# A change to a kernel

A Trainium2 kernel in raw Bass. Each change is traced through the code before it is run; then its result is given, and at the end why.

## The inputs

The reference program's inputs, by name, type and shape:

~~~text
x: float32 [6250, 256]
src: int32 [200000]
dst: int32 [200000]
L0_gnn_W_qkv: float32 [256, 768]
L0_gnn_W_o: float32 [256, 256]
L0_gnn_ln1_g: float32 [256]
L0_gnn_ln1_b: float32 [256]
L0_gnn_W_i: float32 [256, 1024]
L0_gnn_W_out2: float32 [1024, 256]
L0_gnn_ln2_g: float32 [256]
L0_gnn_ln2_b: float32 [256]
L0_ffn_sW1: float32 [256, 256]
L0_ffn_sb1: float32 [256]
L0_ffn_sW2: float32 [256, 128]
L0_ffn_sb2: float32 [128]
L0_ffn_sW3: float32 [128, 256]
L0_ffn_sb3: float32 [256]
L0_ffn_eW1: float32 [4, 256, 128]
L0_ffn_eb1: float32 [4, 128]
L0_ffn_eW2: float32 [4, 128, 64]
L0_ffn_eb2: float32 [4, 64]
L0_ffn_eW3: float32 [4, 64, 256]
L0_ffn_eb3: float32 [4, 256]
L0_ffn_gW: float32 [256, 4]
L0_ffn_gb: float32 [4]
~~~

## The kernel

This version passes the check below. Parts that the changes do not touch are left out, as marked.

~~~python
import concourse.bass as bass
from concourse import mybir
from contextlib import ExitStack
F32, BF16, I32 = mybir.dt.float32, mybir.dt.bfloat16, mybir.dt.int32
ALU, ACT, AX = mybir.AluOpType, mybir.ActivationFunctionType, mybir.AxisListType
class Shape:
    def __init__(s, nodes, edges, dim, heads):
        s.P = 128
        s.V, s.E, s.D, s.H = nodes, edges, dim, heads
        s.HD = dim // heads
        s.BLK = -(-nodes // s.P)
        s.TAIL = nodes - (s.BLK - 1) * s.P
        s.G = 8
        s.EC = -(-edges // s.P)
# ... lines 15 to 22 stand in the diff
        s.ROWS = s.RT * s.P
        s.SLOTS = s.ROWS * s.SL
        s.NT = 2
        s.TN = max(n for n in range(1, s.P + 1) if nodes % (s.NT * n) == 0)
        s.NOWHERE = 1.0e6
        s.NEG = -1.0e30
        s.EMPTY = -1.0e20
def build_prepare(nc, S, K, x, src, dst, w_qkv):
    P, D = S.P, S.D
    with ExitStack() as ctx:
        def sb(name, shape, dt):
            return ctx.enter_context(nc.sbuf_tensor(f"prep_{name}", shape, dt))
        def pb(name, shape, dt):
            return ctx.enter_context(nc.psum_tensor(f"prep_{name}", shape, dt))
        def sem(name):
            return K.stack.enter_context(nc.semaphore(f"prep_{name}"))
        src_i = sb("src_i", [P, S.EC], I32)
        part_i = sb("part_i", [P, S.EC], I32)
        w_sb = sb("w_qkv", [P, 2, 3 * D], F32)
        xt = sb("xt", [P, 2, D], F32)
        stats = sb("stats", [P, 2, 6], F32)
        mv = sb("mv", [P, 2, 2], F32)
        std = sb("std", [P, 2, 1], F32)
        rstd = sb("rstd", [P, 2, 1], F32)
        eps = sb("eps", [P, 1], F32)
        ht = sb("ht", [P, 2, D], F32)
        hT = sb("hT", [P, 2, 2, P], F32)
        qkv = sb("qkv", [P, 2, 3 * D], F32)
        hi1 = sb("hi1", [P, 2, S.G, S.BLK], BF16)
        lo1 = sb("lo1", [P, 2, S.G, P], BF16)
        empty_slots = sb("empty_slots", [P, S.SLOTS // P], I32)
        zero_marks = sb("zero_marks", [P, S.RT], F32)
        hT_ps = pb("hT_ps", [P, 2, P], F32)
        kv_ps = pb("kv_ps", [P, 2 * D], F32)
        q_ps = pb("q_ps", [P, D], F32)
        deg_ps = pb("deg_ps", [S.BLK, P], F32)
        src_in, dst_in, w_in = sem("src_in"), sem("dst_in"), sem("w_in")
        x_in = [sem("x_in0"), sem("x_in1")]
        const, filled, tables = sem("const"), sem("filled"), sem("tables")
        lohi = sem("lohi")
        bn, mvd, sq, rs, hn = sem("bn"), sem("mvd"), sem("sq"), sem("rs"), sem("hn")
# ... lines 64 to 79 left out
        def _(sp):
# ... lines 81 to 95 left out
            def step(t, b, n, first):
                if not first:
                    sp.wait_ge(hn, t - 1)
                    sp.sem_inc(turns_sp, 1)
                sp.dma_start(xt[0:n, b, :], x[bass.ds(t * P, n), :]).then_inc(x_in[b], 16)
# ... lines 101 to 104 left out
        def _(pool):
# ... lines 106 to 111 left out
            nc.gpsimd.memset(K.before[:], 1.0).then_inc(const, 1)
# ... lines 113 to 117 left out
            nc.gpsimd.affine_select(out=K.before[:], in_=K.before[:], compare_op=ALU.is_gt, fill=0.0, base=0,
# ... lines 119 to 123 left out
            nc.gpsimd.tensor_copy(K.before_b[:], K.before[:]).then_inc(const, 1)
# ... lines 125 to 127 left out
        def _(dve):
# ... lines 129 to 136 left out
            nc.vector.tensor_scalar(K.pad[:], src_i[:], float(S.V), S.NOWHERE, ALU.is_ge, ALU.mult).then_inc(lohi, 1)
# ... lines 138 to 141 left out
            def step(t, b, n, first):
# ... lines 143 to 147 left out
                for j in range(GPT):
                    g = GPT * t + j
                    if not (first and b == 0 and j < 2):
                        dve.wait_ge(counted, g - 1)
                    nc.vector.tensor_tensor(
                        hi1[:, j % 2], K.iota_b[:, 0:S.BLK].unsqueeze(1).to_broadcast([P, S.G, S.BLK]),
                        K.hi[:, bass.ds(g * S.G, S.G)].unsqueeze(2).to_broadcast([P, S.G, S.BLK]),
                        ALU.is_equal).then_inc(hi_ok, 1)
                    nc.vector.tensor_tensor(
                        lo1[:, j % 2], K.iota_b[:].unsqueeze(1).to_broadcast([P, S.G, P]),
                        K.lo[:, bass.ds(g * S.G, S.G)].unsqueeze(2).to_broadcast([P, S.G, P]),
                        ALU.is_equal).then_inc(lo_ok, 1)
                    if j == 1:
# ... lines 161 to 163 left out
                        if not first:
                            dve.wait_ge(stored[b], (t - b) * 24)
                            dve.wait_ge(tr, t - 1)
                        nc.vector.tensor_scalar(ht[0:n, b, :], xt[0:n, b, :], mv[0:n, b, 0:1], rstd[0:n, b, :],
                                                ALU.subtract, ALU.mult).then_inc(hn, 1)
                dve.wait_ge(mm, t + 1)
                if not first:
# ... lines 171 to 176 left out
        def _(act):
            act.wait_ge(const, 12)
            def step(t, b, n, first):
# ... lines 180 to 182 left out
                nc.scalar.activation(hT[:, b, :, 0:n], hT_ps[:, :, 0:n], ACT.Copy).then_inc(hTd, 1)
                act.wait_ge(mm, t + 1)
                if not first:
                    act.wait_ge(stored[b], (t - b) * 24)
                nc.scalar.activation(qkv[0:n, b, 0:D], q_ps[0:n, :], ACT.Copy,
                                     scale=float(S.HD) ** -0.5).then_inc(qd, 1)
                rows = bass.ds(t * P, n)
# ... lines 190 to 198 left out
        def _(pe):
# ... lines 200 to 202 left out
            def step(t, b, n, first):
                for j in range(GPT):
# ... lines 205 to 207 left out
                    last_group = not first and isinstance(t, int) and j == GPT - 1
                    for c in range(S.G):
                        last = nc.tensor.matmul(deg_ps[:], hi1[:, j % 2, c, :], lo1[:, j % 2, c, :],
                                                start=(first and b == 0 and j == 0 and c == 0),
                                                stop=(last_group and c == S.G - 1), skip_group_check=True)
                    last.then_inc(counted, 1)
                    if j == 2:
                        pe.wait_ge(hn, t + 1)
                        if not (first and b == 0):
# ... lines 217 to 222 left out
                if not (first and b == 0):
# ... lines 224 to 233 left out
def build_rows(nc, S, K):
    P = S.P
    with ExitStack() as ctx:
        def sb(name, shape, dt):
            return ctx.enter_context(nc.sbuf_tensor(f"rows_{name}", shape, dt))
        def pb(name, shape, dt):
            return ctx.enter_context(nc.psum_tensor(f"rows_{name}", shape, dt))
# ... lines 241 to 254 left out
        base_ps = pb("base_ps", [P, 1], F32)
        target_ps = pb("target_ps", [P, S.BLK], F32)
        base2_ps = pb("base2_ps", [P, 1], F32)
# ... lines 258 to 261 left out
        def _(dve):
# ... lines 263 to 268 left out
            then(nc.vector.tensor_single_scalar(di[:], K.degree[:], float(S.SL - 1), ALU.add))
            then(nc.vector.tensor_single_scalar(di[:], di[:], 3, ALU.arith_shift_right))
            then(nc.vector.tensor_single_scalar(rows[:], di[:], 1.0, ALU.max))
            then(nc.vector.tensor_tensor(rows[:], rows[:], K.is_node[:], ALU.mult))
            then(nc.vector.tensor_tensor_scan(upto[:], ones[0:S.BLK, 0:P], rows[:], 0.0, ALU.mult, ALU.add))
# ... lines 274 to 278 left out
            then(nc.vector.tensor_single_scalar(K.pointer[:, 1, S.G, :], start[:], float(S.SL), ALU.mult))
            then(nc.vector.tensor_scalar(target[:], K.is_node[:], -S.NOWHERE, S.NOWHERE, ALU.mult, ALU.add))
# ... lines 281 to 284 left out
            then(nc.vector.tensor_tensor_scan(cum[:], ones[:], mark[:], 0.0, ALU.mult, ALU.add))
            nc.vector.tensor_single_scalar(flag[:], mark[:], S.NEG, ALU.mult).then_inc(e, 1)
# ... lines 287 to 289 left out
        @block.tensor
        def _(pe):
            pe.wait_ge(e, 1)
            nc.tensor.matmul(base_ps[0:S.BLK, :], K.before[0:S.BLK, 0:S.BLK], upto[:, P - 1:P],
                             start=True, stop=True).then_inc(pm, 1)
            pe.wait_ge(e, 2)
            nc.tensor.transpose(target_ps[:], target[:], K.ident[0:S.BLK, 0:S.BLK]).then_inc(pm, 1)
            pe.wait_ge(e, 4)
            nc.tensor.matmul(base2_ps[:], K.before[:], cum[:, S.RT - 1:S.RT], start=True, stop=True).then_inc(pm, 1)
        @block.gpsimd
        def _(pool):
            pool.wait_ge(e, 3)
            pool.wait_ge(d, 1)
            for c in range(S.BLK):
                pool.indirect_dma_start(
                    out=K.mark_table, out_offset=bass.IndirectOffsetOnAxis(ap=target_i[:, c:c + 1], axis=0),
                    in_=ones[:, 0:1], in_offset=None, bounds_check=S.ROWS - 1, oob_is_err=False).then_inc(sc, 16)
            pool.wait_ge(sc, 16 * S.BLK)
        @block.sync
        def _(sp):
            sp.wait_ge(sc, 16 * S.BLK)
            sp.dma_start(mark[:], K.mark_table.rearrange("(p c) o -> p (c o)", p=P)).then_inc(ld, 16)
            sp.wait_ge(e, 4)
            sp.dma_start(K.flag_table[0:S.ROWS].rearrange("(p c) -> p c", p=P), flag[:]).then_inc(st, 16)
            sp.dma_start(K.flag_table[S.ROWS:S.ROWS + 1].rearrange("(p c) -> p c", p=1),
                         flag[0:1, 0:1]).then_inc(st, 16)
            sp.wait_ge(e, 5)
            sp.dma_start(K.node_table.rearrange("(p c) -> p c", p=P), node[:]).then_inc(st, 16)
            sp.wait_ge(st, 48)
def build_slots(nc, S, K):
    P, G, HALF = S.P, S.G, S.G // 2
    with ExitStack() as ctx:
        def sb(name, shape, dt):
            return ctx.enter_context(nc.sbuf_tensor(f"slots_{name}", shape, dt))
        def pb(name, shape, dt):
            return ctx.enter_context(nc.psum_tensor(f"slots_{name}", shape, dt))
        def sem(name):
            return K.stack.enter_context(nc.semaphore(f"slots_{name}"))
        hi1 = sb("hi1", [P, 2, G, S.BLK], BF16)
        lo1 = sb("lo1", [P, 2, G, P], BF16)
# ... lines 330 to 336 stand in the diff
        hiT_ps = [pb(f"hiT_ps{h}", [S.BLK, HALF, P], BF16) for h in range(2)]
        same_ps = [pb(f"same_ps{h}", [P, HALF, P], F32) for h in range(2)]
        run_ps = [pb(f"run_ps{h}", [S.BLK, HALF, P], F32) for h in range(2)]
        at_ps = [pb(f"at_ps{h}", [P, HALF, P], F32) for h in range(2)]
        onehots = sem("onehots")
        turned = sem("turned")
        hiT_ok = sem("hiT_ok")
        grams = sem("grams")
        runs = sem("runs")
        masked = sem("masked")
        moved = sem("moved")
        looked = sem("looked")
        picks = sem("picks")
        slots = sem("slots")
        dsts = sem("dsts")
        scattered = [sem("scattered0"), sem("scattered1")]
        turns, turns_pe = sem("turns"), sem("turns_pe")
        block = ctx.enter_context(nc.Block())
        def groups(engine, step):
            step(0, 0, True)
            step(1, 1, True)
            with engine.Fori(1, S.GROUPS // 2) as i:
                step(2 * i, 0, False)
                step(2 * i + 1, 1, False)
        @block.vector
        def _(dve):
            def one_hots(g, b, first, col):
                if not first:
                    dve.wait_ge(looked, 2 * g - 2)
                nc.vector.tensor_tensor(
                    hi1[:, b], K.iota_b[:, 0:S.BLK].unsqueeze(1).to_broadcast([P, G, S.BLK]),
                    K.hi[:, col].unsqueeze(2).to_broadcast([P, G, S.BLK]), ALU.is_equal).then_inc(onehots, 1)
                nc.vector.tensor_tensor(
                    lo1[:, b], K.iota_b[:].unsqueeze(1).to_broadcast([P, G, P]),
                    K.lo[:, col].unsqueeze(2).to_broadcast([P, G, P]), ALU.is_equal).then_inc(onehots, 1)
# ... lines 372 to 384 stand in the diff
                    if not first or (b and h):
                        dve.wait_ge(looked, 2 * g - 2 + h)
                    before = K.pointer[:, b, HALF, :] if h else K.pointer[:, 1 - b, G, :]
# ... lines 388 to 401 stand in the diff
                if not first:
                    dve.wait_ge(scattered[b], (g - b) * 8 * G)
                nc.vector.tensor_tensor(slot_i[:, b, :], slot_f[:, b, :], K.pad[:, bass.ds(g * G, G)],
                                        ALU.add).then_inc(slots, 1)
            groups(dve, step)
        @block.tensor
        def _(pe):
            def ahead(g, b, first):
                pe.wait_ge(onehots, 2 * g + 2)
                for h in range(2):
                    if not first:
                        pe.wait_ge(hiT_ok, 4 * g - 2 + 2 * h)
                    pe.sem_inc(turns_pe, 1)
                    for c in range(HALF):
                        last = nc.tensor.transpose(hiT_ps[h][:, c, :], hi1[:, b, h * HALF + c, :], K.ident_b[:])
                    last.then_inc(turned, 1)
                for h in range(2):
                    if not first:
                        pe.wait_ge(moved, 2 * g - 1 + h)
                    for c in range(HALF):
                        for k in range(c + 1):
                            last = nc.tensor.matmul(run_ps[h][:, c, :], hi1[:, b, h * HALF + k, :],
                                                    lo1[:, b, h * HALF + k, :], start=k == 0, stop=k == c)
                    last.then_inc(runs, 1)
                for h in range(2):
                    pe.wait_ge(hiT_ok, 4 * g + 2 + 2 * h)
                    if not first:
                        pe.wait_ge(masked, 2 * g - 1 + h)
                    for c in range(HALF):
                        v = hiT_b[:, h * HALF + c, :]
                        last = nc.tensor.matmul(same_ps[h][:, c, :], v, v, start=True, stop=True)
# ... lines 433 to 440 stand in the diff
                        k = h * HALF + c
                        pointer = K.pointer[:, b, k, :] if k else K.pointer[:, 1 - b, G, :]
                        nc.tensor.matmul(at_ps[h][:, c, :], hiT_f[:, k, :], pointer, start=True, stop=False)
                        last = nc.tensor.matmul(at_ps[h][:, c, :], same[:, k, :], lo1[:, b, k, :],
                                                start=False, stop=True)
                    last.then_inc(looked, 1)
            ahead(0, 0, True)
            look(0, 0, True)
            ahead(1, 1, False)
            look(1, 1, True)
            with pe.Fori(1, S.GROUPS // 2) as i:
                ahead(2 * i, 0, False)
                look(2 * i, 0, False)
                ahead(2 * i + 1, 1, False)
                look(2 * i + 1, 1, False)
        @block.scalar
        def _(act):
            def step(g, b, first):
                for h in range(2):
                    part = slice(h * HALF, (h + 1) * HALF)
                    act.wait_ge(turned, 2 * g + h + 1)
                    if not (first and b == 0):
                        act.wait_ge(looked, 2 * g - 1 + h)
                    nc.scalar.activation(hiT_b[:, part, :], hiT_ps[h][:], ACT.Copy).then_inc(hiT_ok, 1)
                    nc.scalar.activation(hiT_f[:, part, :], hiT_ps[h][:], ACT.Copy).then_inc(hiT_ok, 1)
                if not first:
                    act.wait_ge(scattered[b], (g - b) * 8 * G)
                nc.scalar.activation(dst_s[:, b, :], K.dst_i[:, bass.ds(g * G, G)], ACT.Copy).then_inc(dsts, 1)
            groups(act, step)
        @block.gpsimd
        def _(pool):
            def step(g, b, first):
                pool.wait_ge(slots, g + 1)
                pool.wait_ge(dsts, g + 1)
                pool.sem_inc(turns, 1)
                for c in range(G):
                    pool.indirect_dma_start(
                        out=K.slot_table, out_offset=bass.IndirectOffsetOnAxis(ap=slot_i[:, b, c:c + 1], axis=0),
                        in_=dst_s[:, b, c:c + 1], in_offset=None, bounds_check=S.SLOTS - 1,
                        oob_is_err=False).then_inc(scattered[b], 16)
            groups(pool, step)
            pool.wait_ge(scattered[0], 8 * G * S.GROUPS)
            pool.wait_ge(scattered[1], 8 * G * S.GROUPS)
def build_attention(nc, S, K):
    P, D, H, SL, NB, MB, T = S.P, S.D, S.H, S.SL, S.NB, S.MB, S.RT
    GATHERS = 16 * (SL + 1)
    with ExitStack() as ctx:
        def sb(name, shape, dt):
            return ctx.enter_context(nc.sbuf_tensor(f"att_{name}", shape, dt))
        def pb(name, shape, dt):
            return ctx.enter_context(nc.psum_tensor(f"att_{name}", shape, dt))
        def sem(name):
            return K.stack.enter_context(nc.semaphore(f"att_{name}"))
        idx = sb("idx", [P, MB, SL], I32)
        node = sb("node", [P, MB], I32)
        first_node = sb("first_node", [P, MB], I32)
        flags = sb("flags", [H, MB, P + 1], F32)
# ... lines 498 to 504 stand in the diff
        raw = sb("raw", [P, SL, H], F32)
        score = sb("score", [P, NB, SL, H], F32)
        rawmax = sb("rawmax", [P, H], F32)
        rowmax = sb("rowmax", [P, NB, H], F32)
        upto = sb("upto", [H, NB, P], F32)
        top = sb("top", [H, NB, P], F32)
        drop = sb("drop", [H, NB], F32)
        shifted = sb("shifted", [P, NB, SL, H], F32)
        e = sb("e", [P, NB, SL, H], F32)
        esum = sb("esum", [P, NB, H], F32)
        fade = sb("fade", [H, NB], F32)
        fadeT = sb("fadeT", [P, NB, 2], F32)
        new_att = sb("new_att", [P, 2], F32)
        new_den = sb("new_den", [H, 1], F32)
# ... lines 519 to 526 stand in the diff
        turns, turns_pe, turns_sp = sem("turns"), sem("turns_pe"), sem("turns_sp")
        multiplied = sem("multiplied")
        reduced = sem("reduced")
        absents = sem("absents")
        scored = sem("scored")
        rawmaxed = sem("rawmaxed")
        maxed = sem("maxed")
        maxT = sem("maxT")
        scanned = sem("scanned")
        dropped = sem("dropped")
        topped = sem("topped")
        shifts = sem("shifts")
        exps = sem("exps")
        esums = sem("esums")
        weighted = sem("weighted")
        locals_ = sem("locals")
        hot = sem("hot")
        fades = sem("fades")
        spread = sem("spread")
        fadesT = sem("fadesT")
        summed = sem("summed")
        columns = sem("columns")
        placed = sem("placed")
        block = ctx.enter_context(nc.Block())
        def tiles(engine, step):
            for u in range(MB):
                step(0, u)
            with engine.Fori(1, T // MB) as i:
                for u in range(MB):
                    step(i, u)
        def before(i, u):
            return (i, u - 1) if u else (i - 1, MB - 1)
        def turn(i, u):
            return i * (MB // NB) + u // NB
        def starts(i, u):
            return isinstance(i, int) and i == 0 and u == 0
        def has(i, u, back):
            return not isinstance(i, int) or MB * i + u >= back
        @block.sync
        def _(sp):
            def step(i, u):
                t = MB * i + u
                if has(i, u, MB):
                    sp.wait_ge(placed, 4 * (t - MB + 1))
                    sp.sem_inc(turns_sp, 1)
                    sp.wait_ge(gathered[u % NB], GATHERS * (turn(i, u) - MB // NB + 1))
                    sp.sem_inc(turns_sp, 1)
                sp.dma_start(idx[:, u, :],
                             K.slot_table[bass.ds(t * (P * SL), P * SL)].rearrange("(p c) o -> p (c o)", p=P))\
                  .then_inc(tabled[u], 16)
                sp.dma_start(node[:, u:u + 1], K.node_table[bass.ds(t * P, P)].rearrange("(p o) -> p o", o=1))\
                  .then_inc(tabled[u], 16)
                sp.dma_start(first_node[:, u:u + 1],
                             K.node_table[bass.ds(t * P, 1)].rearrange("(p o) -> p o", o=1).to_broadcast([P, 1]))\
                  .then_inc(tabled[u], 16)
                sp.dma_start(flags[:, u, :],
                             K.flag_table[bass.ds(t * P, P + 1)].rearrange("(o c) -> o c", o=1).to_broadcast([H, P + 1]))\
                  .then_inc(tabled[u], 16)
            tiles(sp, step)
        @block.gpsimd
        def _(pool):
            for b in range(NB):
                nc.gpsimd.memset(kv[b][:], 0.0).then_inc(prep, 1)
            nc.gpsimd.memset(upto[:, NB - 1, P - 1:P], S.EMPTY).then_inc(prep, 1)
            nc.gpsimd.memset(K.attT[:], 0.0).then_inc(prep, 1)
            nc.gpsimd.memset(K.denT[:], 0.0).then_inc(prep, 1)
            sp3 = K.spreader[:].rearrange("h (a b) -> h a b", b=S.HD)
            nc.gpsimd.memset(K.spreader[:], 0.0).then_inc(prep, 1)
            pool.wait_ge(prep, NB + 4)
            nc.gpsimd.affine_select(out=sp3, in_=sp3, compare_op=ALU.not_equal, fill=1.0, base=0,
                                    pattern=[[-1, H], [0, S.HD]], channel_multiplier=1).then_inc(prep, 1)
            def step(i, u):
                t, b = MB * i + u, u % NB
                pool.wait_ge(tabled[u], 64 * (i + 1))
                if has(i, u, NB):
                    pool.wait_ge(weighted, t - NB + 1)
                pool.sem_inc(turns, 1)
                pool.indirect_dma_start(
                    out=q[b][:], out_offset=None, in_=K.q_dram,
                    in_offset=bass.IndirectOffsetOnAxis(ap=node[:, u:u + 1], axis=0),
                    bounds_check=S.V - 1, oob_is_err=False).then_inc(gathered[b], 16)
                for j in range(SL):
                    pool.indirect_dma_start(
                        out=kv[b][:, j, :], out_offset=None, in_=K.kv_dram,
                        in_offset=bass.IndirectOffsetOnAxis(ap=idx[:, u, j:j + 1], axis=0),
                        bounds_check=S.V - 1, oob_is_err=False).then_inc(gathered[b], 16)
            tiles(pool, step)
        @block.vector
        def _(dve):
            dve.wait_ge(prep, NB + 5)
            def shift(i, u):
                t, b = MB * i + u, u % NB
                dve.wait_ge(topped, t + 1)
                if has(i, u, NB):
                    dve.wait_ge(exps, t - NB + 1)
                nc.vector.tensor_tensor(shifted[:, b], score[:, b], top_ps[:].unsqueeze(1).to_broadcast([P, SL, H]),
# ... lines 623 to 631 stand in the diff
            def sums(i, u):
                t, b = MB * i + u, u % NB
                dve.wait_ge(exps, t + 1)
                nc.vector.tensor_reduce(esum[:, b, :], e[:, b].rearrange("p s h -> p h s"), AX.X, ALU.add)\
                    .then_inc(esums, 1)
            def step(i, u):
                t, b = MB * i + u, u % NB
                pb_, pi, pu = (u - 1) % NB, *before(i, u)
                dve.wait_ge(gathered[b], GATHERS * (turn(i, u) + 1))
                if not starts(i, u):
                    dve.wait_ge(reduced, t)
                nc.vector.tensor_tensor(prod[:], kv[b][:, :, 0:D], q[b][:].unsqueeze(1).to_broadcast([P, SL, D]),
                                        ALU.mult).then_inc(multiplied, 1)
                if not starts(i, u):
                    shift(pi, pu)
                dve.wait_ge(multiplied, t + 1)
                if not starts(i, u):
                    dve.wait_ge(scored, t)
                nc.vector.tensor_reduce(raw[:].rearrange("p s h -> p (s h)"),
                                        prod[:].rearrange("p s (h c) -> p (s h) c", h=H), AX.X, ALU.add)\
                    .then_inc(reduced, 1)
                nc.vector.tensor_scalar(absent[:], idx[:, u, :], float(S.V), S.NEG, ALU.is_ge, ALU.mult)\
                    .then_inc(absents, 1)
                dve.wait_ge(reduced, t + 1)
                dve.wait_ge(absents, t + 1)
                nc.vector.tensor_tensor(score[:, b], raw[:], absent[:].unsqueeze(2).to_broadcast([P, SL, H]),
                                        ALU.add).then_inc(scored, 1)
                dve.wait_ge(scored, t + 1)
                nc.vector.tensor_reduce(rawmax[:], score[:, b].rearrange("p s h -> p h s"), AX.X, ALU.max)\
                    .then_inc(rawmaxed, 1)
                dve.wait_ge(rawmaxed, t + 1)
                nc.vector.tensor_single_scalar(rowmax[:, b, :], rawmax[:], S.EMPTY, ALU.max).then_inc(maxed, 1)
                nc.vector.tensor_tensor(local[:, b:b + 1], node[:, u:u + 1], first_node[:, u:u + 1],
                                        ALU.subtract).then_inc(locals_, 1)
                if not starts(i, u):
                    sums(pi, pu)
                dve.wait_ge(locals_, t + 1)
                if has(i, u, NB):
                    dve.wait_ge(summed, t - NB + 1)
                nc.vector.tensor_scalar(onehot[:, b, :], K.iota_f[:], local[:, b:b + 1], None, ALU.is_equal)\
                    .then_inc(hot, 1)
                dve.wait_ge(maxT, t + 1)
                if not starts(i, u):
                    dve.wait_ge(scanned, 2 * t)
                nc.vector.tensor_tensor_scan(upto[:, b, :], flags[:, u, 0:P], maxT_ps[:], upto[:, pb_, P - 1:P],
                                             ALU.add, ALU.max).then_inc(scanned, 1)
                dve.wait_ge(scanned, 2 * t + 1)
                nc.vector.tensor_tensor_scan(top[:, b, ::-1], flags[:, u, P:0:-1], upto[:, b, ::-1], S.NEG,
                                             ALU.add, ALU.max).then_inc(scanned, 1)
                dve.wait_ge(scanned, 2 * t + 2)
                nc.vector.scalar_tensor_tensor(out=drop[:, b:b + 1], in0=upto[:, pb_, P - 1:P],
                                               scalar=flags[:, u, 0:1], in1=top[:, b, 0:1], op0=ALU.add,
                                               op1=ALU.subtract).then_inc(dropped, 1)
                if not starts(i, u):
                    weigh(pi, pu)
            tiles(dve, step)
            last = (T // MB - 1, MB - 1)
            shift(*last)
            sums(*last)
            weigh(*last)
# ... lines 692 to 710 stand in the diff
                nc.tensor.transpose(maxT_ps[:], rowmax[:, b, :], K.ident[:]).then_inc(maxT, 1)
                pe.wait_ge(scanned, 2 * t + 2)
                if not starts(i, u):
                    pe.wait_ge(shifts, t)
                pe.sem_inc(turns_pe, 1)
                nc.tensor.transpose(top_ps[:], top[:, b, :], K.ident[0:H, 0:H]).then_inc(topped, 1)
                pe.wait_ge(fades, t + 1)
                if not starts(i, u):
                    pe.wait_ge(fadesT, t)
                for k in range(2):
# ... lines 721 to 730 stand in the diff
            def exponentials(i, u):
                t, b = MB * i + u, u % NB
                act.wait_ge(shifts, t + 1)
                if has(i, u, NB):
                    act.wait_ge(weighted, t - NB + 1)
                nc.scalar.activation(e[:, b], shifted[:, b], ACT.Exp).then_inc(exps, 1)
            def place(i, u):
# ... lines 738 to 747 stand in the diff
                                         bias=new_att[:, k:k + 1], scale=fadeT[:, b, k:k + 1]).then_inc(placed, 1)
                nc.scalar.activation(K.denT[:, bass.ds(n0, 1)], K.denT[:, bass.ds(n0, 1)], ACT.Identity,
                                     bias=new_den[:], scale=fade[:, b:b + 1]).then_inc(placed, 1)
                act.wait_ge(placed, 4 * t + 4)
            def step(i, u):
                t, b = MB * i + u, u % NB
                if not starts(i, u):
                    exponentials(*before(i, u))
                act.wait_ge(dropped, t + 1)
# ... lines 757 to 766 stand in the diff
    TN, NT = S.TN, S.NT
    N = TN * NT
    GR = S.V // N
    FF = A.w_i.shape[1]
    FC = FF // P
    NE, E1, E2 = A.e_w1.shape[0], A.e_w1.shape[2], A.e_w2.shape[2]
    M1, M2 = A.s_w1.shape[1], A.s_w2.shape[1]
    assert GR * N == S.V and GR % 2 == 1 and E1 == P and M2 == P and M1 == 2 * P and D == 2 * P
    with ExitStack() as ctx:
        def sb(name, shape, dt):
            return ctx.enter_context(nc.sbuf_tensor(f"mlp_{name}", shape, dt))
        def pb(name, shape, dt):
            return ctx.enter_context(nc.psum_tensor(f"mlp_{name}", shape, dt))
        def sem(name):
            return K.stack.enter_context(nc.semaphore(f"mlp_{name}"))
        w_o = sb("w_o", [P, 2, D], F32)
        w_i = sb("w_i", [P, 2, FF], F32)
        w_2 = sb("w_2", [P, FC, D], F32)
        s_w1 = sb("s_w1", [P, 2, M1], F32)
        s_w2 = sb("s_w2", [P, 2, M2], F32)
        s_w3 = sb("s_w3", [P, D], F32)
        e_w1 = sb("e_w1", [P, NE, 2, E1], F32)
        e_w2 = sb("e_w2", [P, NE, E2], F32)
        e_w3 = sb("e_w3", [E2 + 1, NE, D], F32)
        g_w = sb("g_w", [P, 2, NE], F32)
        s_b1 = sb("s_b1", [P, 2], F32)
        s_b2 = sb("s_b2", [P, 1], F32)
        s_b3 = sb("s_b3", [1, D], F32)
        e_b1 = sb("e_b1", [P, NE], F32)
        e_b2 = sb("e_b2", [E2, NE], F32)
        g_b = sb("g_b", [P, NE], F32)
        gains = sb("gains", [P, 4, D], F32)
        ones = sb("ones", [1, P], F32)
        minus_half = sb("minus_half", [P, NT], F32)
        earlier = sb("earlier", [P, NE, NE], F32)
        h = sb("h", [TN, 2, NT, D], F32)
        xr = sb("xr", [TN, 2, NT, D], F32)
        attn = sb("attn", [P, 2, N], F32)
        z = sb("z", [TN, NT, D], F32)
        stats = sb("stats", [TN, NT, 6], F32)
# ... lines 807 to 829 left out
        den_ps = pb("den_ps", [P, 2, N], F32)
        ya_ps = pb("ya_ps", [TN, NT, D], F32)
        yb_ps = pb("yb_ps", [TN, NT, D], F32)
        tr_ps = pb("tr_ps", [P, 2, N], F32)
        mm_ps = [pb(f"mm_ps{i}", [P, 2, N], F32) for i in range(2)]
        o_ps = [pb(f"o_ps{i}", [TN, 2, D], F32) for i in range(2)]
# ... lines 836 to 882 left out
        def _(sp):
# ... lines 884 to 903 left out
            load(g_b[:], A.g_b.rearrange("(o n) -> o n", o=1).to_broadcast([P, NE]))
            for i, v in enumerate((A.ln1_g, A.ln1_b, A.ln2_g, A.ln2_b)):
                load(gains[:, i, :], v.rearrange("(o n) -> o n", o=1).to_broadcast([P, D]))
            def fetch(g, b, again):
                rows = bass.ds(g * N, N)
# ... lines 909 to 914 left out
            def store(g, b):
                sp.wait_ge(results, NT * g + NT)
                sp.sem_inc(turns_pool, 1)
                sp.dma_start(out[bass.ds(g * N, N), :].rearrange("(j p) n -> p j n", p=TN), res[:, b])\
# ... lines 919 to 953 left out
        def _(dve):
            dve.wait_ge(consts, 5)
            nc.vector.tensor_single_scalar(K.denT[:], K.denT[:], 0.5, ALU.max).then_inc(rden, 1)
            dve.wait_ge(rden, 1)
            nc.vector.reciprocal(K.denT[:], K.denT[:]).then_inc(rden, 1)
# ... lines 959 to 966 left out
            def normalise(c, v, o, count, eps, gain):
# ... lines 968 to 976 left out
                for j in range(NT):
                    last = nc.vector.tensor_scalar(o[:, j, :], v[:, j, :], mv[:, j, 0:1], rstd[:, j:j + 1],
                                                   ALU.subtract, ALU.mult)
# ... lines 980 to 982 left out
                gb = [gains[0:TN, gain + i, :].unsqueeze(1).to_broadcast([TN, NT, D]) for i in range(2)]
                c.then(nc.vector.tensor_tensor(o, o, gb[0], ALU.mult))
                return nc.vector.tensor_tensor(o, o, gb[1], ALU.add)
            def spread_out(g):
# ... lines 987 to 989 left out
                nc.vector.tensor_tensor(attn[:], K.attT[:, :, bass.ds(g * N, N)], den_ps[:], ALU.mult)\
# ... lines 991 to 1008 left out
            def gates(g, c):
                dve.wait_ge(logits, g + 1)
                c.then(nc.vector.tensor_tensor(lg[:], o_ps[0][:, :, 0:NE],
                                               g_b[0:TN, :].unsqueeze(1).to_broadcast([TN, NT, NE]), ALU.add))
                c.then(nc.vector.tensor_reduce(g1[:], lg[:], AX.X, ALU.max))
                wide = g1[:].unsqueeze(2).to_broadcast([TN, NT, NE])
# ... lines 1015 to 1018 left out
                c.then(nc.vector.tensor_tensor(pg[:], g3[:], wide, ALU.mult))
                c.then(nc.vector.tensor_reduce(g1[:], pg[:], AX.X, ALU.max))
                nc.vector.tensor_tensor(g2[:], pg[:], wide, ALU.subtract).then_inc(ex_in, 1)
                mine = pg[:].unsqueeze(3).to_broadcast([TN, NT, NE, NE])
                other = pg[:].unsqueeze(2).to_broadcast([TN, NT, NE, NE])
                c.then(nc.vector.tensor_tensor(beats[:], other, mine, ALU.is_gt))
                c.then(nc.vector.tensor_tensor(ties[:], other, mine, ALU.is_equal))
                c.then(nc.vector.tensor_tensor(ties[:], ties[:],
                                               earlier[0:TN].unsqueeze(1).to_broadcast([TN, NT, NE, NE]), ALU.mult))
# ... lines 1028 to 1031 left out
                c.then(nc.vector.tensor_tensor(wt[:], wt[:], g3[:], ALU.mult))
                c.then(nc.vector.tensor_reduce(g1[:], wt[:], AX.X, ALU.add))
                c.then(nc.vector.reciprocal(g1[:], g1[:]))
                nc.vector.tensor_tensor(wt[:], wt[:], wide, ALU.mult).then_inc(lgs, 1)
            def finish(g, b, c):
# ... lines 1037 to 1039 left out
                for j in range(NT):
                    r = res[:, b, j, :]
                    for i in range(3):
# ... lines 1043 to 1046 left out
                        for k, e in ((1, 0),) if i == 0 else ((0, 1), (1, 2)) if i == 1 else ((0, 3),):
                            last = nc.vector.scalar_tensor_tensor(
                                out=r, in0=ps[:, k, :], scalar=wt[:, j, e:e + 1], in1=r,
                                op0=ALU.mult, op1=ALU.add)
# ... lines 1051 to 1079 left out
        def _(pe):
# ... lines 1081 to 1083 left out
            def spread_sums(g):
                if not is_int(g, 0):
                    pe.wait_ge(normed, g)
                for k in range(2):
                    last = nc.tensor.matmul(den_ps[:, k, :], K.spreader[:, k * P:(k + 1) * P],
                                            K.denT[:, bass.ds(g * N, N)], start=True, stop=True)
# ... lines 1090 to 1185 left out
        def _(act):
            act.wait_ge(weights, WEIGHTS)
            act.wait_ge(consts, 5)
            def step(g, b, more, back):
                if not is_int(g, GR):
                    at = mm_base(g, False)
                    act.wait_ge(preTs, 2 * g if not is_int(g, 0) else 1)
                    nc.scalar.activation(preT[:], tr_ps[:], ACT.Copy).then_inc(copied, 1)
# ... lines 1194 to 1199 left out
                if back:
# ... lines 1201 to 1203 left out
                    nc.scalar.activation(xnT[:], tr_ps[:], ACT.Copy).then_inc(copied, 1)
# ... lines 1205 to 1231 left out
def bass_gnn_ffn(nc, x, src, dst, w_qkv, w_o, ln1_g, ln1_b, w_i, w_out2, ln2_g, ln2_b, s_w1, s_b1, s_w2, s_b2,
                 s_w3, s_b3, e_w1, e_b1, e_w2, e_b2, e_w3, e_b3, g_w, g_b, out):
    S = Shape(x.shape[0], src.shape[0], x.shape[1], 8)
    K = Kept()
# ... lines 1236 to 1239 left out
    K.h_dram = nc.dram_tensor("h_rows", [S.V, S.D], F32).ap()
    K.q_dram = nc.dram_tensor("q_rows", [S.V, S.D], F32).ap()
    K.kv_dram = nc.dram_tensor("kv_rows", [S.V, 2 * S.D], F32).ap()
    K.slot_table = nc.dram_tensor("slot_table", [S.SLOTS, 1], I32).ap()
    K.mark_table = nc.dram_tensor("mark_table", [S.ROWS, 1], F32).ap()
    K.flag_table = nc.dram_tensor("flag_table", [S.ROWS + 1], F32).ap()
    K.node_table = nc.dram_tensor("node_table", [S.ROWS], I32).ap()
    with ExitStack() as ctx:
        K.stack = ctx
        def sb(name, shape, dt, into=ctx):
            return into.enter_context(nc.sbuf_tensor(name, shape, dt))
        K.ident = sb("ident", [S.P, S.P], F32)
        K.ident_b = sb("ident_b", [S.P, S.P], BF16)
        K.before = sb("before", [S.P, S.P], F32)
        K.before_b = sb("before_b", [S.P, S.P], BF16)
        K.iota_i = sb("iota_i", [S.P, S.P], I32)
        K.iota_b = sb("iota_b", [S.P, S.P], BF16)
        K.iota_f = sb("iota_f", [S.P, S.P], F32)
        K.is_node = sb("is_node", [S.BLK, S.P], F32)
# ... lines 1259 to 1268 left out
        K.attT = sb("attT", [S.P, 2, S.V + S.P], F32)
        K.denT = sb("denT", [S.H, S.V + S.P], F32)
        K.spreader = sb("spreader", [S.H, S.D], F32)
# ... lines 1272 to 1293 left out
~~~

## The check

Each version is built for the chip and then run in the instruction-level simulator with its race detector on. The run must end, and the outputs must be finite and agree with the reference within bounds. A version can fail by a data race, a semaphore race, a deadlock, NaN or inf, wrong values, a read of memory that it has not written, or a refusal by the build. The simulator fills memory that was never written with NaN and refuses most reads of bytes that still belong to an earlier tile. The race detector takes semaphore waits and drains, with what follows from them, as order. Queue order serves between TensorE's matmuls and transposes, except in the row-tile case below; on another engine it does not order a compute instruction's write after an earlier compute instruction's read, whatever the distance. It also counts as data races, when nothing orders them, two engines on one PSUM bank and 32-partition quadrant, reads included; two matmuls from different row tiles of one tiling mode into one bank and quadrant; and two Pool instructions in which different Q7 cores both read or both write the same 16 partitions, the cores being counted from each operand's start partition. A wait on an engine's compute instruction covers its earlier compute instructions. Most reads of SBUF or PSUM bytes last written under another tensor's name are refused, padding included.

## Change 1, to the kernel above

~~~diff
--- before.py
+++ after.py
@@ -15,8 +15,8 @@
         s.EC = -(-s.EC // (4 * s.G)) * 4 * s.G
         s.GROUPS = s.EC // s.G
         s.SL = 8
-        s.NB = 3
-        s.MB = 6
+        s.NB = 4
+        s.MB = 8
         rows = -(-(edges + s.SL * nodes) // s.SL)
         s.RT = -(-rows // s.P)
         s.RT = -(-s.RT // s.MB) * s.MB
@@ -330,7 +330,7 @@
         hiT_b = sb("hiT_b", [S.BLK, G, P], BF16)
         hiT_f = sb("hiT_f", [S.BLK, G, P], F32)
         same = sb("same", [P, G, P], BF16)
-        picked = sb("picked", [P, P], F32)
+        picked = sb("picked", [P, G, P], F32)
         slot_f = sb("slot_f", [P, 2, G], F32)
         slot_i = sb("slot_i", [P, 2, G], I32)
         dst_s = sb("dst_s", [P, 2, G], I32)
@@ -372,13 +372,6 @@
             one_hots(0, 0, True, slice(0, G))
             def step(g, b, first):
                 for h in range(2):
-                    dve.wait_ge(grams, 2 * g + h + 1)
-                    if not (first and b == 0):
-                        dve.wait_ge(looked, 2 * g - 1 + h)
-                    nc.vector.tensor_tensor(same[:, h * HALF:(h + 1) * HALF, :], same_ps[h][:],
-                                            K.before_b[:].unsqueeze(1).to_broadcast([P, HALF, P]),
-                                            ALU.mult).then_inc(masked, 1)
-                for h in range(2):
                     dve.wait_ge(runs, 2 * g + h + 1)
                     if not (first and b == 0 and h == 0):
                         dve.wait_ge(moved, 2 * g + h)
@@ -388,14 +381,19 @@
                     nc.vector.tensor_tensor(K.pointer[:, b, 1 + h * HALF:1 + (h + 1) * HALF, :], run_ps[h][:],
                                             before.unsqueeze(1).to_broadcast([S.BLK, HALF, P]),
                                             ALU.add).then_inc(moved, 1)
+                for h in range(2):
+                    dve.wait_ge(grams, 2 * g + h + 1)
+                    if not (first and b == 0):
+                        dve.wait_ge(looked, 2 * g - 1 + h)
+                    nc.vector.tensor_tensor(same[:, h * HALF:(h + 1) * HALF, :], same_ps[h][:],
+                                            K.before_b[:].unsqueeze(1).to_broadcast([P, HALF, P]),
+                                            ALU.mult).then_inc(masked, 1)
                 one_hots(g + 1, 1 - b, first and b == 0, bass.ds((g + 1) * G, G))
                 for c in range(G):
                     dve.wait_ge(looked, 2 * g + 1 + c // HALF)
-                    if not (first and b == 0 and c == 0):
-                        dve.wait_ge(picks, G * g + c)
                     if not first and c == 0:
                         dve.wait_ge(slots, g - 1)
-                    nc.vector.tensor_tensor_reduce(out=picked[:], in0=at_ps[c // HALF][:, c % HALF, :],
+                    nc.vector.tensor_tensor_reduce(out=picked[:, c, :], in0=at_ps[c // HALF][:, c % HALF, :],
                                                    in1=lo1[:, b, c, :], scale=1.0, scalar=0.0, op0=ALU.mult,
                                                    op1=ALU.add, accum_out=slot_f[:, b, c:c + 1]).then_inc(picks, 1)
                 dve.wait_ge(picks, G * g + G)
@@ -433,8 +431,8 @@
                     last.then_inc(grams, 1)
             def look(g, b, first):
                 for h in range(2):
+                    pe.wait_ge(moved, 2 * g + h + 1)
                     pe.wait_ge(masked, 2 * g + h + 1)
-                    pe.wait_ge(moved, 2 * g + h + 1)
                     if not (first and b == 0):
                         pe.wait_ge(picks, G * g - HALF + h * HALF)
                     for c in range(HALF):
@@ -498,7 +496,7 @@
         kv = [sb(f"kv{b}", [P, SL, 2 * D], F32) for b in range(NB)]
         q = [sb(f"q{b}", [P, D], F32) for b in range(NB)]
         prod = sb("prod", [P, SL, D], F32)
-        ev = sb("ev", [P, SL, D], F32)
+        ev = [sb(f"ev{k}", [P, SL, D], F32) for k in range(2)]
         local = sb("local", [P, NB], F32)
         onehot = sb("onehot", [P, NB, P], F32)
         absent = sb("absent", [P, SL], F32)
@@ -519,8 +517,8 @@
         maxT_ps = pb("maxT_ps", [H, P], F32)
         top_ps = pb("top_ps", [P, H], F32)
         fade_ps = pb("fade_ps", [P, 2], F32)
-        att_ps = pb("att_ps", [P, 2, P], F32)
-        den_ps = pb("den_ps", [H, P], F32)
+        att_ps = [pb(f"att_ps{k}", [P, 2, P], F32) for k in range(2)]
+        den_ps = [pb(f"den_ps{k}", [H, P], F32) for k in range(2)]
         tabled = [sem(f"tabled{m}") for m in range(MB)]
         gathered = [sem(f"gathered{b}") for b in range(NB)]
         prep = sem("prep")
@@ -623,9 +621,9 @@
                                         ALU.subtract).then_inc(shifts, 1)
             def weigh(i, u):
                 t, b = MB * i + u, u % NB
-                if has(i, u, 1):
-                    dve.wait_ge(summed, t)
-                nc.vector.tensor_tensor(ev[:].rearrange("p s (h c) -> p s h c", h=H),
+                if has(i, u, 2):
+                    dve.wait_ge(summed, t - 1)
+                nc.vector.tensor_tensor(ev[u % 2][:].rearrange("p s (h c) -> p s h c", h=H),
                                         kv[b][:, :, D:2 * D].rearrange("p s (h c) -> p s h c", h=H),
                                         e[:, b].unsqueeze(3).to_broadcast([P, SL, H, S.HD]),
                                         ALU.mult).then_inc(weighted, 1)
@@ -692,19 +690,22 @@
         @block.tensor
         def _(pe):
             pe.wait_ge(prep, NB + 5)
-            def attend(i, u):
+            def attend(i, u, k):
                 t, b = MB * i + u, u % NB
-                pe.wait_ge(weighted, t + 1)
-                if has(i, u, 1):
-                    pe.wait_ge(placed, 4 * t)
-                for k in range(2):
-                    for j in range(SL):
-                        nc.tensor.matmul(att_ps[:, k, :], ev[:, j, k * P:(k + 1) * P], onehot[:, b, :],
-                                         start=j == 0, stop=j == SL - 1)
-                nc.tensor.matmul(den_ps[:], esum[:, b, :], onehot[:, b, :], start=True, stop=True)\
-                    .then_inc(summed, 1)
+                if k == 0:
+                    pe.wait_ge(weighted, t + 1)
+                    if has(i, u, 2):
+                        pe.wait_ge(placed, 4 * t - 4)
+                for j in range(SL):
+                    nc.tensor.matmul(att_ps[u % 2][:, k, :], ev[u % 2][:, j, k * P:(k + 1) * P], onehot[:, b, :],
+                                     start=j == 0, stop=j == SL - 1)
+                if k == 1:
+                    nc.tensor.matmul(den_ps[u % 2][:], esum[:, b, :], onehot[:, b, :], start=True, stop=True)\
+                        .then_inc(summed, 1)
             def step(i, u):
                 t, b = MB * i + u, u % NB
+                if has(i, u, 2):
+                    attend(*before(*before(i, u)), 0)
                 pe.wait_ge(maxed, t + 1)
                 if not starts(i, u):
                     pe.wait_ge(scanned, 2 * t)
@@ -721,10 +722,12 @@
                     last = nc.tensor.matmul(fade_ps[:, k:k + 1], K.spreader[:, k * P:(k + 1) * P], fade[:, b:b + 1],
                                             start=True, stop=True)
                 last.then_inc(spread, 1)
-                if not starts(i, u):
-                    attend(*before(i, u))
+                if has(i, u, 2):
+                    attend(*before(*before(i, u)), 1)
             tiles(pe, step)
-            attend(T // MB - 1, MB - 1)
+            for u in (MB - 2, MB - 1):
+                for k in range(2):
+                    attend(T // MB - 1, u, k)
         @block.scalar
         def _(act):
             act.wait_ge(prep, NB + 5)
@@ -738,10 +741,10 @@
                 t, b = MB * i + u, u % NB
                 n0 = act.value_load(first_node[0:1, u:u + 1], min_val=0, max_val=S.V)
                 act.wait_ge(summed, t + 1)
-                nc.scalar.activation(new_att[:], att_ps[:, :, 0], ACT.Copy).then_inc(columns, 1)
-                nc.scalar.activation(new_den[:], den_ps[:, 0:1], ACT.Copy).then_inc(columns, 1)
-                nc.scalar.activation(K.attT[:, :, bass.ds(n0 + 1, P - 1)], att_ps[:, :, 1:P], ACT.Copy)
-                nc.scalar.activation(K.denT[:, bass.ds(n0 + 1, P - 1)], den_ps[:, 1:P], ACT.Copy).then_inc(placed, 1)
+                nc.scalar.activation(new_att[:], att_ps[u % 2][:, :, 0], ACT.Copy).then_inc(columns, 1)
+                nc.scalar.activation(new_den[:], den_ps[u % 2][:, 0:1], ACT.Copy).then_inc(columns, 1)
+                nc.scalar.activation(K.attT[:, :, bass.ds(n0 + 1, P - 1)], att_ps[u % 2][:, :, 1:P], ACT.Copy)
+                nc.scalar.activation(K.denT[:, bass.ds(n0 + 1, P - 1)], den_ps[u % 2][:, 1:P], ACT.Copy).then_inc(placed, 1)
                 act.wait_ge(columns, 2 * t + 2)
                 for k in range(2):
                     nc.scalar.activation(K.attT[:, k, bass.ds(n0, 1)], K.attT[:, k, bass.ds(n0, 1)], ACT.Identity,
@@ -757,10 +760,11 @@
                 nc.scalar.activation(fade[:, b:b + 1], drop[:, b:b + 1], ACT.Exp).then_inc(fades, 1)
                 act.wait_ge(spread, t + 1)
                 nc.scalar.activation(fadeT[:, b, :], fade_ps[:], ACT.Copy).then_inc(fadesT, 1)
-                if not starts(i, u):
-                    place(*before(i, u))
+                if has(i, u, 2):
+                    place(*before(*before(i, u)))
             tiles(act, step)
             exponentials(T // MB - 1, MB - 1)
+            place(T // MB - 1, MB - 2)
             place(T // MB - 1, MB - 1)
 def build_dense(nc, S, K, A, out):
     P, D, H = S.P, S.D, S.H
~~~

### Trace

1. Hunks, in order.
 - Shape: NB 3→4, MB 6→8. RT becomes a multiple of 8, and every attention ring indexed by b or u grows.
 - `picked` gains a G axis (512 B → 4 KiB).
 - Slots DVE: the `masked` loop moves below the `moved` loop. The `picks` wait inside the c loop goes.
 - Slots PE `look`: the two waits swap.
 - `ev`, `att_ps` and `den_ps` become pairs indexed by u % 2.
 - `weigh`: wait `summed` ≥ t-1 from the third tile on.
 - `attend`: split by k, two tiles behind, wait `placed` ≥ 4t-4. The tail has four calls.
 - `place`: reads the pair, runs two tiles behind, and has an extra tail call.

2. Constants. MB % NB = 0, and MB is even, so u % 2 and u % 4 equal t % 2 and t % 4 across iterations. `turn` = 2i + u//4. Memset increments are NB + upto + attT + denT + spreader = 8 = NB+4, then affine_select gives 9 = NB+5; the waits agree. `upto[:, NB - 1, P - 1:P]` is slot 3, and tile 0 has `pb_` = (0-1)%4 = 3. For tile 8, `pb_` = 3 is tile 7's slot. These hold.

3. Do extra RT tiles break the slot layout? ROWS and SLOTS derive from RT, and the bound `edges + SL*nodes` already leaves unused rows. More wholly empty tiles are the same kind of row: flags come from `mark`, and attT is V+P wide for a window starting at node V-1. The lines computing `node` are left out; nothing printed depends on the old multiple.

4. Slots, moving `moved` first: which order was carried by the earlier `looked` wait? For g=1, h=0, DVE now writes K.pointer[1,1:5] with no `looked` wait. The look at g=0 reads pointer[0,k] and pointer[1,G], index 8, so there is no overlap. For h=1 it writes [1,5:9], index 8 included; `if not first or (b and h): dve.wait_ge(looked, 2 * g - 2 + h)` asks for 1, which is look(0) h=0, the one holding the k=0 read. For g=2, h=0 waits 2: look(0) complete, the last reader of pointer[0,1:5]. For h=1 it waits 3, look(1) h=0, reader of pointer[0,8]. The wait was already exact without the mask loop ahead of it.

5. Can that order deadlock? PE `ahead(g)` issues transposes, runs, then grams. Runs need moved 2g-1+h, from group g-1. DVE takes runs 2g+1 and 2g+2, needing only looks of g-1, then grams 2g+1 and 2g+2. Grams need masked 2g-1+h, also from g-1. `look(g)` needs moved and masked of g, both issued before DVE blocks on looked 2g+1. One_hots(g+1) comes before the picks, so `ahead(g+1)` is fed. With g=0: moved 2, masked 2, looked 1 and 2, picks 8; look(1) asks picks 4 and 8. No cycle. The swapped waits are both still there.

6. Removed `picks` wait: is there a write-after-write on `picked`? Within a group each c writes its own 512 B, and `slot_f[:, b, c:c+1]` differs too. Across groups, `dve.wait_ge(picks, G * g + G)` stands at the end of the step, before group g+1 rewrites picked[c]. slot_f[b] reuse is held by slots ≥ g-1, which is group g-2's reader. lo1[1-b], rewritten by one_hots(g+1), was last read by DVE in group g-1, covered by that same end wait, and by PE, covered by looked ≥ 2g. No access is left loose.

7. PSUM in attention: maxT, top, fade, two att, two den make seven tensors, none over 1 KiB; the eight banks of the Trainium skill's PSUM page suffice if each takes one. Do pairs share a bank? In the passing code DVE's `shift(t-1)` may read top_ps while PE writes fade_ps (that matmul waits only on fades and fadesT). At 32 B and 8 B those would collide if packed, so separate banks are what the passing check supports. The pair lies in two banks.

8. att_ps across the split. `attend(s, 0)` does eight matmuls into [:,0,:] with stop at j=7; one step later k=1 starts in the same bank. The PSUM page says a first_mm clears the bank's bits and not its data. The k=0 group is already complete, so its sums stay. The transposes and fade matmuls between them hit other tensors.

9. Reuse of att_ps[s%2]: `pe.wait_ge(placed, 4 * t - 4)` for tile s is 4(s-1), meaning tiles 0..s-2 placed; s-2 is the previous user. Tile 2 waits 4: place(0) done. Tiles 0 and 1 skip by `has(i, u, 2)`. Within Fori at u=0, `before(*before(i,0))` = (i-1,6); with i=1 that is tile 6. At u=1 it is (i-1,7). ACT reads only after summed ≥ s+1, raised by the den matmul after both k halves. den_ps is covered alike.

10. ev[s%2]: weigh(s) waits summed ≥ s-1, so tiles 0..s-2 were consumed. Other operands of the later attend: onehot[b] is rewritten at tile t after summed ≥ t-3, tile t-4 consumed. esum[b] is written by sums(t-1) in step t; its last reader is tile t-5, and step t-1 waited summed ≥ t-4, which includes tile t-5. weighted ≥ s+1 covers esum(s) and onehot(s), issued earlier on DVE.

11. Other rings under lag two. place(s), in ACT step s+2, reads fade[b] and fadeT[b], rewritten at s+4; place ends with `act.wait_ge(placed, 4 * t + 4)`. first_node[u] is reloaded for tile t after placed ≥ 4(t-7), so value_load of t-8 is past. The same line covers idx, node and flags through summed. kv[b] and q[b] are refilled after weighted ≥ t-3. SP's gathered value, GATHERS*(turn-1), is tile t-8's total, already implied by placed, so no other increment decides it.

12. Deadlock over a middle trip, t=10. PE starts with attend(8,0): weighted 9 comes from weigh(8) at the end of DVE step 9; placed 28 means place(6), ACT step 8. place(6) needs summed 7, which is attend(6,1) at the end of PE step 8. DVE step 9's weigh(8) needs summed 7, also there. ACT step 9's place(7) needs summed 8: attend(7,1) at the end of PE step 9, reached through fades 10, which ACT issues before place(7). DVE step 10 then gets exps 10 from ACT step 10. Each points backward.

13. Start and tail. Steps 0 and 1 have no attend or place; DVE weigh(0) and weigh(1) skip the summed wait. At the end with T tiles: weigh(T-1) needs summed T-2, tile T-3, from PE step T-1. PE tail: attend(T-2) needs place(T-4), ACT step T-2; attend(T-1) needs place(T-3), ACT step T-1. ACT then does exponentials(T-1), place(T-2), place(T-1). Each tile is attended and placed once, in order, so the running fade of attT stays right.

14. Unwritten memory: kv3 is memset by the NB loop; ev1, att_ps1 and den_ps1 are written whole before reading; `picked` is never read. The PSUM-reading ACT copies and DVE operands are of the former kind.

15. Space. With D=256 (asserted) and H=8: kv +16 KiB, ev +8, q +1, flags +1, the rest about 3, so about 29 KiB more, to roughly 107 KiB for attention. attT, denT and the edge tables depend on V and E, and no total is formed here. About twenty `value_load`s at most are traced on ACT; the Trainium skill does not say how many registers it has.

16. Weighing: no unordered access, cycle or missing value appears. The remaining doubt is SBUF size, which is not totalled here. The riskiest new access is `attend(s,0)` overwriting att_ps[s%2], closed by `pe.wait_ge(placed, 4 * t - 4)`. The forecast is a pass.

Verdict before the run: it passes the check (chance of passing: 84 in 100).

### Result

The version passed the check.

## Why change 1 passed

A near version deadlocked:

~~~text
DeadlockException: Deadlock detected!
simulate(): machine quiescent with 39 timeline(s) still parked — deadlock:
  core 0 I-1800: parked on SemWait { wait: SyncWait { sync_type: semaphore, id: 185, ant_name: Some("att_placed"), wait_mode: sem_ge_reg, wait_value: None, wait_reg: Some("SP_tmp_1797") }, receive_overhead_ns: 0 }
  core 0 I-2109: parked on SemWait { wait: SyncWait { sync_type: semaphore, id: 177, ant_name: Some("att_weighted"), wait_mode: sem_ge_imm, wait_value: Some(1), wait_reg: None }, receive_overhead_ns: 8 }
[cut]
~~~

From that version to this one:

~~~diff
--- before.py
+++ after.py
@@ -705,6 +705,6 @@
             def step(i, u):
                 t, b = MB * i + u, u % NB
-                if not starts(i, u):
-                    attend(*before(i, u), 0)
+                if has(i, u, 2):
+                    attend(*before(*before(i, u)), 0)
                 pe.wait_ge(maxed, t + 1)
                 if not starts(i, u):
@@ -723,9 +723,10 @@
                                             start=True, stop=True)
                 last.then_inc(spread, 1)
-                if not starts(i, u):
-                    attend(*before(i, u), 1)
+                if has(i, u, 2):
+                    attend(*before(*before(i, u)), 1)
             tiles(pe, step)
-            for k in range(2):
-                attend(T // MB - 1, MB - 1, k)
+            for u in (MB - 2, MB - 1):
+                for k in range(2):
+                    attend(T // MB - 1, u, k)
         @block.scalar
         def _(act):
@@ -760,8 +761,9 @@
                 act.wait_ge(spread, t + 1)
                 nc.scalar.activation(fadeT[:, b, :], fade_ps[:], ACT.Copy).then_inc(fadesT, 1)
-                if not starts(i, u):
-                    place(*before(i, u))
+                if has(i, u, 2):
+                    place(*before(*before(i, u)))
             tiles(act, step)
             exponentials(T // MB - 1, MB - 1)
+            place(T // MB - 1, MB - 2)
             place(T // MB - 1, MB - 1)
 def build_dense(nc, S, K, A, out):
~~~

The easiest break is the first half of `attend`, which now runs at the top of a PE step, ahead of that step's `maxT` transpose. It waits `pe.wait_ge(weighted, t + 1)`, and DVE raises `weighted` for a tile only at the end of the following step, in `weigh(pi, pu)`, after `dve.wait_ge(maxT, t + 1)`.

The near version called `attend(*before(i, u), 0)`. In PE step 1 this waits for `weighted` 1. `weigh(0)` is at the end of DVE step 1 and first needs `maxT` 2, which the same PE queue issues only after that wait. The message fits: I-2109 is parked on `att_weighted` with value 1, which PE step 1 waits for and which Pool also waits for before it refills slot 0 for tile 4; the lines shown do not name its engine. I-1800, on `att_placed` with an `SP_tmp` register, is SP, likely stuck downstream.

Here `attend(*before(*before(i, u)), 0)` first runs in PE step 2. It needs `weigh(0)` from DVE step 1, whose `maxT` 2 came from PE step 1. ACT has to shift too: with `place` one tile behind, `place(0)` in ACT step 1 would need `summed` 1 from PE step 2, which waits `fades` 3 from ACT step 2 (not run). The rule is in the code: each queue runs in order, so a wait must not depend on a later instruction of its own queue.

On a chip. No chip run of this version is shown, and a pass in the simulator leaves that open.

The trace in hindsight. Step 12 decided it. It follows `weighted`, `placed`, `summed` and `fades` round tile 10 and finds every edge backward: `weighted` 9 comes from DVE step 9, `placed` 28 from ACT step 8. Step 13 does the same for the start and the tail. Their counts hold on recount.

Step 15's "roughly 107 KiB for attention" holds on recount: the printed tensors sum to about 106 KiB: kv 64, ev 16, prod 8, flags about 4, q 4, the rest about 10. Step 8 is false in one detail: the k=1 half does not start "one step later" but at the end of the same PE step; its argument about the bank is unaffected.

Step 7 infers separate PSUM banks from the passing check, and step 3 rests partly on left-out `node` lines. The pass settles these for the simulator, along with step 15's open doubts over SBUF space and `value_load` registers.

To carry over. When a piece of pipelined work moves to the front of an engine's step, check that what it waits for does not depend on something the same queue issues later in that step. If the lag grows to allow it, check that the consumer's lag and the drain after the loop grow too.
